# A change to a kernel

A Trainium2 kernel in raw Bass. Each change is traced through the code before it is run; then its result is given, and at the end why.

## The inputs

From the reference program:

~~~python
kernel_name = 'mk_macaron_d1_jaxref_r8_d6e7a3'
_drawn_inputs = setup_inputs
def setup_inputs(seed: int=0):
    np.random.seed(seed)
    _w = jnp.asarray
    def _L0_attn_setup():
        import jax, jax.numpy as jnp
        import numpy as np
        C = 128
        H = 16
        K = 2
        B, N = (4, 512)
        def _heads(t):
            shp = t.shape
            d = shp[-1] // H
            t = t.reshape(shp[:-1] + (H, d))
            return jnp.swapaxes(t, -2, -3)
        key = jax.random.key(seed)
        ks_ = jax.random.split(key, 12)
        s = 1.0 / np.sqrt(C)
        inp = {'x': jax.random.normal(ks_[0], (B, N, C), dtype=jnp.float32), 'Wq': jax.random.normal(ks_[1], (C, C), dtype=jnp.float32) * s, 'bq': jnp.zeros((C,), dtype=jnp.float32), 'Wk': jax.random.normal(ks_[2], (K, C, C), dtype=jnp.float32) * s, 'bk': jnp.zeros((K, C), dtype=jnp.float32), 'Wv': jax.random.normal(ks_[3], (K, C, C), dtype=jnp.float32) * s, 'bv': jnp.zeros((K, C), dtype=jnp.float32), 'Wo': jax.random.normal(ks_[4], (C, C), dtype=jnp.float32) * s, 'bo': jnp.zeros((C,), dtype=jnp.float32), 'ln_g': jnp.ones((C,), dtype=jnp.float32), 'ln_b': jnp.zeros((C,), dtype=jnp.float32)}
        return inp
    _L0_attn_in = _L0_attn_setup()
    def _L0_ffn_setup():
        import jax, jax.numpy as jnp
        import numpy as np
        B, T, DIM = (2, 256, 128)
        H, DH, E, K = (16, 64, 8, 2)
        key = jax.random.key(seed)
        ks = jax.random.split(key, 7)
        s = 0.02
        return {'x': jax.random.normal(ks[0], (B, T, DIM), jnp.float32), 'Wq': jax.random.normal(ks[1], (H, DH, DIM), jnp.float32) * s, 'Wk': jax.random.normal(ks[2], (H, DH, DIM), jnp.float32) * s, 'Wv': jax.random.normal(ks[3], (E, DH, DIM), jnp.float32) * s, 'Ws': jax.random.normal(ks[4], (H, E, DIM), jnp.float32) * s, 'Wd': jax.random.normal(ks[5], (H, E, DIM), jnp.float32) * s, 'Wo': jax.random.normal(ks[6], (E, DIM, DH), jnp.float32) * s}
    _L0_ffn_in = _L0_ffn_setup()
    _d = {'L0_attn_x': _L0_attn_in['x'], 'L0_attn_Wq': _L0_attn_in['Wq'], 'L0_attn_bq': _L0_attn_in['bq'], 'L0_attn_Wk': _L0_attn_in['Wk'], 'L0_attn_bk': _L0_attn_in['bk'], 'L0_attn_Wv': _L0_attn_in['Wv'], 'L0_attn_bv': _L0_attn_in['bv'], 'L0_attn_Wo': _L0_attn_in['Wo'], 'L0_attn_bo': _L0_attn_in['bo'], 'L0_attn_ln_g': _L0_attn_in['ln_g'], 'L0_attn_ln_b': _L0_attn_in['ln_b'], 'L0_ffn_Wq': _L0_ffn_in['Wq'], 'L0_ffn_Wk': _L0_ffn_in['Wk'], 'L0_ffn_Wv': _L0_ffn_in['Wv'], 'L0_ffn_Ws': _L0_ffn_in['Ws'], 'L0_ffn_Wd': _L0_ffn_in['Wd'], 'L0_ffn_Wo': _L0_ffn_in['Wo']}
    _x0 = _d['L0_attn_x']
    _d['L0_attn_x'] = jax.random.normal(jax.random.fold_in(jax.random.key(seed), 1), (32, 256, 128), dtype=_x0.dtype)
    del _x0
    return _d
def setup_inputs(seed=0):
    import zlib
    import numpy as np
    out = dict(_drawn_inputs(seed))
    spreads = {'L0_attn_bq': (0.0, 0.1),
     'L0_attn_bk': (0.0, 0.614),
     'L0_attn_bv': (0.0, 0.597),
     'L0_attn_bo': (0.0, 0.1),
     'L0_attn_ln_g': (1.0, 0.2),
     'L0_attn_ln_b': (0.0, 0.1)}
    factors = {'L0_ffn_Wq': 8.0,
     'L0_ffn_Wk': 8.0,
     'L0_ffn_Wv': 4.11,
     'L0_ffn_Ws': 5.856,
     'L0_ffn_Wd': 6.32,
     'L0_ffn_Wo': 4.148}
    for name, (base, spread) in spreads.items():
        noise = np.random.default_rng([zlib.crc32(name.encode()), seed]).standard_normal(out[name].shape)
        drawn = base * np.exp(spread * noise) if base else spread * noise
        out[name] = jnp.asarray(drawn.astype(out[name].dtype))
    for name, factor in factors.items():
        out[name] = (out[name] * factor).astype(out[name].dtype)
    return out
~~~

## The kernel

This version passes the check below. Parts that the changes do not touch are left out, as marked.

~~~python
from contextlib import ExitStack
import concourse.bass as bass
from concourse import mybir
F32 = mybir.dt.float32
F32R = mybir.dt.float32r
BF16 = mybir.dt.bfloat16
ALU = mybir.AluOpType
ACT = mybir.ActivationFunctionType
AX_X = mybir.AxisListType.X
P = 128
EPS = 1e-5
BANKS = 4
XRING = 10
LOWEST = -3.0e38
LEAD = 7
PICKS = 13
SHARES = 4
MASKS = 4
def macaron_kernel(nc, x, WqT, WkT, WvT, WgT, WoT, aWq, aWkv, aWo, b_q, b_kv, b_k, b_o, ln_g, ln_b,
                   ident_d, diagv_d, diago_d, ramp_d, heads_d, out):
    NSEQ, T, C = x.shape
    NT = T // P
    E, DH = WoT.shape[1], WoT.shape[0]
    H = WqT.shape[1] // DH
    QSCALE = float(DH) ** -0.5
    SSCALE = (1.0 / 512.0) ** 2
    assert C == P and 2 * DH == P and T == 2 * P and H == 16 and E == 8 and NSEQ >= LEAD
    ctx = ExitStack()
    with ctx:
        def sb(name, shape, dtype=F32):
            return ctx.enter_context(nc.sbuf_tensor(name, shape, dtype))
        def semaphore(name):
            return ctx.enter_context(nc.semaphore(name))
        def dram(name, shape):
            return nc.dram_tensor(name, shape, F32, kind="Internal").ap()
# ... lines 36 to 56 left out
        X = sb("X", [P, XRING, NT, C])
        XN = sb("XN", [P, NT, C])
        XT = sb("XT", [P, 4, 2, T], F32R)
        STAT = sb("STAT", [P, 3, NT, 6])
        MV = sb("MV", [P, 3, NT, 2])
        RSTD = sb("RSTD", [P, 3, NT])
        QK = sb("QK", [P, 2, 2, 2, T], F32R)
        NMAX = sb("NMAX", [P, 2, 2, NT])
        PB = sb("PB", [P, 2, 2, NT, T])
        PT = sb("PT", [P, 4, NT, T])
        SUM = sb("SUM", [P, 2, NT, H])
        V = sb("V", [P, 2, H, NT, DH])
        GS = sb("GS", [P, 2 * H * NT, E])
        GM = sb("GM", [P, 2 * H * NT, E])
        EQ = sb("EQ", [P, 2 * H * NT, E], BF16)
        FW = sb("FW", [P, 2 * H * NT, E], BF16)
        F1 = sb("F1", [P, 2 * H * NT, E], BF16)
        F2 = sb("F2", [P, 2 * H * NT, E], BF16)
        MAXV = sb("MAXV", [P, 2, 2 * H * NT])
        MAXR = sb("MAXR", [P, 2 * H * NT], BF16)
        SG = sb("SG", [P, 2, H * NT])
        T1 = sb("T1", [P, H * NT, E])
        T2 = sb("T2", [P, H * NT, E])
        MIX = sb("MIX", [P, E, NT, H])
        MASK = sb("MASK", [P, MASKS, H * NT, E], BF16)
        RSUM = sb("RSUM", [P, H * NT])
        MASKR = sb("MASKR", [P, H, NT, E])
        PJ = sb("PJ", [P, E, NT, DH])
        PR = sb("PR", [P, 8, NT * DH])
        MT = sb("MT", [P, 8, NT * H])
        BT = sb("BT", [P, 16, 8, H])
        VM = sb("VM", [P, 2, 4, 2, NT * DH])
        AO = sb("AO", [P, 2, 4 * NT * DH])
        AR = sb("AR", [P, 16, NT * DH])
        MASKT = sb("MASKT", [P, 16, NT * E])
        MB = sb("MB", [P, 32, E, 8])
        OT = sb("OT", [P, E, P])
        AXN = sb("AXN", [P, NT, C + 1])
        AXT = sb("AXT", [P, T])
        GRAM = sb("GRAM", [P, C + 1])
        GK = sb("GK", [P, 2 * C])
        KSUM = sb("KSUM", [P, 2])
        SV = sb("SV", [P, 2, C])
        S0 = sb("S0", [P, C])
        ST = sb("ST", [P, C])
        AQ = sb("AQ", [P, T])
        AA = sb("AA", [P, NT, C])
        AAN = sb("AAN", [P, NT, C])
        AAT = sb("AAT", [P, T])
# ... lines 106 to 110 left out
        psS = ctx.enter_context(nc.psum_tensor("psS", [P, 2, 2, NT, T], F32))
        psT = ctx.enter_context(nc.psum_tensor("psT", [P, BANKS, 512], F32))
# ... lines 113 to 115 left out
        raw_g = stage[:, 2 * H * DH + E * DH:2 * H * DH + E * DH + 2 * H * E]
        order = [(s, True) for s in range(LEAD)]
        for s in range(NSEQ):
            order.append((s, False))
            if s + LEAD < NSEQ:
                order.append((s + LEAD, True))
        NPASS = len(order)
        total = 4 * NPASS
        QUARTERS = range(-12, total + 6)
# ... lines 125 to 129 left out
        def runs(p):
            return 0 <= p < NPASS
        def attends(p):
            return runs(p) and order[p][1]
        def works(n):
            return 0 <= n < total
        def items_of(n):
            p, r = divmod(n, 4)
            items = []
            if r == 2 and runs(p + 1):
# ... lines 140 to 142 left out
            if r == 1 and runs(p - 2):
                items += [("output", p - 2, i) for i in range(2)]
            if works(n - 1):
                items.append(("product", n - 1))
            if r == 2 and runs(p - 1):
                items += [("expand", p - 1, b) for b in range(2)]
            if r == 2:
                if runs(p + 3):
                    items.append(("xturn", p + 3))
                if attends(p - 2):
                    items += [("attn_x", p - 2), ("attn_gram", p - 2)]
            if works(n + 1):
                items += [("qk", 2 * n + 2), ("qk", 2 * n + 3)]
            if r == 0:
# ... lines 157 to 167 left out
            if r == 3:
# ... lines 169 to 172 left out
                if attends(p - 2):
                    items.append(("attn_keys", p - 2))
            if works(n):
                items += [("turn", n, t) for t in (2, 3)]
            return items
# ... lines 178 to 181 left out
        s_const = semaphore("s_const")
        s_late = semaphore("s_late")
        s_x = [semaphore(f"s_x{i}") for i in range(XRING)]
        s_out = [semaphore(f"s_out{i}") for i in range(XRING)]
        s_full = [semaphore(f"s_full{i}") for i in range(BANKS)]
        s_free = [semaphore(f"s_free{i}") for i in range(BANKS)]
        s_turned = semaphore("s_turned")
        s_copied = [semaphore(f"s_copied{i}") for i in range(2)]
        s_value = [semaphore(f"s_value{i}") for i in range(2)]
        s_vw = [semaphore(f"s_vw{i}") for i in range(2)]
        s_aow = [semaphore(f"s_aow{i}") for i in range(2)]
        s_bt = [semaphore(f"s_bt{i}") for i in range(2)]
        s_mb = [semaphore(f"s_mb{i}") for i in range(2)]
        (s_whi, s_split, s_resid, s_power, s_score, s_max, s_exp, s_stat, s_rstd, s_xn, s_xhi,
         s_pick, s_share, s_sig, s_mixw, s_mt, s_pjw, s_pr, s_rsum, s_maskr, s_maskw, s_maskt, s_ar,
         s_astat, s_arstd, s_axn, s_bstat, s_brstd, s_bxn, s_qhi, s_st0, s_ksum, s_one, s_xa) = (semaphore(name) for name in (
             "s_whi", "s_split", "s_resid", "s_power", "s_score", "s_max", "s_exp", "s_stat", "s_rstd", "s_xn", "s_xhi",
             "s_pick", "s_share", "s_sig", "s_mixw", "s_mt", "s_pjw", "s_pr", "s_rsum", "s_maskr", "s_maskw", "s_maskt", "s_ar",
             "s_astat", "s_arstd", "s_axn", "s_bstat", "s_brstd", "s_bxn", "s_qhi", "s_st0", "s_ksum", "s_one", "s_xa"))
        def bank(*item):
            return psT[:, place[item] % BANKS, :]
        def wait_full(eng, *item):
            if item in place:
                eng.wait_ge(s_full[place[item] % BANKS], place[item] // BANKS + 1)
        def wait_freed(eng, *item):
            if item in place:
                eng.wait_ge(s_free[place[item] % BANKS], place[item] // BANKS + 1)
        def wait_vacant(eng, *item):
            if place[item] >= BANKS:
                eng.wait_ge(s_free[place[item] % BANKS], place[item] // BANKS)
        def full(*item):
            return s_full[place[item] % BANKS]
        def freed(*item):
            return s_free[place[item] % BANKS]
        def turned(n, t):
            return psS[:, 0, t].rearrange("p n t -> p (n t)") if t < 2 else bank("turn", n, t)
        def wait_turned(eng, n, t):
            if t < 2:
                eng.wait_ge(s_turned, 2 * n + t + 1)
            else:
                wait_full(eng, "turn", n, t)
        def was_turned(n, t):
            return s_turned if t < 2 else full("turn", n, t)
        def was_copied(n, t):
            return s_copied[t] if t < 2 else freed("turn", n, t)
        def wait_copied(eng, n, t):
            if t < 2:
                eng.wait_ge(s_copied[t], n + 1)
            else:
                wait_freed(eng, "turn", n, t)
        def wait_x(eng, p):
            s, first = order[p]
            if first:
                eng.wait_ge(s_x[s % XRING], 16 * (s // XRING + 1))
            else:
                eng.wait_ge(s_xa, s + 1)
        def x_of(p):
            return X[:, order[p][0] % XRING]
        def x_rows(t, s):
            return t[s].rearrange("(p n) c -> p (n c)", n=NT)
        block = ctx.enter_context(nc.Block())
        @block.sync
        def sync_program(eng):
# ... lines 245 to 256 left out
            def store_values(q, half):
                for a in range(2):
                    wait_freed(eng, "values", q, half, a)
                eng.dma_start(Vd[q % 2].rearrange("(k q x) -> q k x", q=P, x=NT * DH)[:, 8 * half:8 * half + 8, :],
                              VM[:, half].rearrange("p g a x -> p (g a) x")).then_inc(s_vw[half], 16)
            def load_values(q, half):
                rows = slice(64 * half, 64 * half + 64)
                eng.wait_ge(s_split, 4)
                eng.wait_ge(s_vw[half], 16 * (q + 1))
                wait_full(eng, "product", 4 * (q - 2) + 3)
                eng.dma_start(V[rows, q % 2].rearrange("p h n d -> p (h n d)"),
                              Vd[q % 2].rearrange("(p x) -> p x", p=P)[rows]).then_inc(s_value[q % 2], 16)
            for n in QUARTERS:
                p, r = divmod(n, 4)
                if r == 0 and runs(p):
                    load_values(p, 1)
# ... lines 273 to 314 left out
                if r == 3 and runs(p + 1):
                    store_values(p + 1, 1)
                if works(n - 1):
                    m = n - 1
                    wait_freed(eng, "product", m)
                    if m >= 8:
                        eng.wait_ge(s_ar, 16 * (m // 4 - 1))
# ... lines 322 to 334 left out
                if r == 3 and runs(p + 2):
                    q = p + 2
                    eng.wait_ge(s_share, SHARES * (q + 1))
                    if q >= 2:
                        eng.wait_ge(s_mt, 16 * (q - 1))
                    eng.dma_start(MIXd[q % 2].rearrange("(p x) -> p x", p=P),
                                  MIX[:, :, :, :].rearrange("p e n h -> p (e n h)")).then_inc(s_mixw, 16)
            for s in range(max(0, NSEQ - XRING), NSEQ):
                eng.wait_ge(s_out[s % XRING], 16 * (s // XRING + 1))
        @block.tensor
        def tensor_program(eng):
            def scores(n, ab):
                wait_freed(eng, "qk", 2 * n + ab)
                if n >= 1:
                    eng.wait_ge(s_exp, 8 * (n - 1) + 4 * ab + 4)
                if n >= 1 and ab == 0:
                    wait_copied(eng, n - 1, 0)
                    wait_copied(eng, n - 1, 1)
                for it in range(NT):
                    for term, (cq, ck) in enumerate(((0, 0), (0, 1), (1, 0))):
                        for j in range(2):
                            own = slice(64 * j, 64 * j + 64)
                            last = eng.matmul(psS[:, ab, j, it, :], QK[own, cq, ab, 0, it * P:(it + 1) * P], QK[own, ck, ab, 1, :],
                                              start=term == 0, stop=term == 2)
                last.then_inc(s_score)
            def values(q, half):
                wait_vacant(eng, "values", q, half, 0)
                wait_vacant(eng, "values", q, half, 1)
                eng.wait_ge(s_bt[half], q + 1)
                eng.wait_ge(s_pr, 16 * (q + 1))
                for k in range(8):
                    for u in range(2):
                        for a in range(2):
                            rows = slice(64 * a, 64 * a + 64)
                            last = eng.matmul(bank("values", q, half, a)[64 * u:64 * u + 64, k * DH:(k + 1) * DH],
                                              BT[rows, 8 * half + k, 4 * u:4 * u + 4].rearrange("p t h -> p (t h)"),
                                              PR[rows, 4 * half + k // NT, k % NT * DH:(k % NT + 1) * DH], start=True, stop=True)
                            if k == 7 and u == 1:
                                last.then_inc(full("values", q, half, a))
            def output(q):
                for i in range(2):
                    wait_vacant(eng, "output", q, i)
                    wait_freed(eng, "expand", q, i)
                eng.wait_ge(s_late, 16 * 15)
                for e in range(E):
                    for i in range(NT):
                        rows = slice(64 * i, 64 * i + 64)
                        last = eng.matmul(bank("output", q, i)[:, 0:C], OT[rows, e, :], wo[rows, e, :], start=e == 0, stop=e == E - 1)
                        if e == E - 1:
                            last.then_inc(full("output", q, i))
            def product(m):
                pm, r = divmod(m, 4)
                wait_vacant(eng, "product", m)
                if r == 0:
                    eng.wait_ge(s_value[pm % 2], 32 * (pm // 2 + 1))
                M = bank("product", m)
                for t in range(4):
                    wait_copied(eng, m, t)
                    for it in range(NT):
                        for jt in range(NT):
                            for u in range(2):
                                cols = slice(it * P + 64 * u, it * P + 64 * u + 64)
                                last = eng.matmul(M[64 * u:64 * u + 64, (t * NT + it) * DH:(t * NT + it + 1) * DH], PT[:, t, jt, cols],
                                                  V[:, pm % 2, 4 * r + t, jt, :], start=jt == 0, stop=jt == NT - 1)
                last.then_inc(full("product", m))
            def expand(q, b):
                wait_vacant(eng, "expand", q, b)
                if b == 0:
                    eng.wait_ge(s_ar, 16 * (q + 1))
                eng.wait_ge(s_mb[b], q + 1)
                for k in range(8):
                    for i in range(NT):
                        dst = bank("expand", q, b)[64 * i:64 * i + 64].rearrange("p (e k) -> p e k", e=E)
                        last = eng.matmul(dst[:, :, 8 * k:8 * k + 8], AR[:, 8 * b + k, i * DH:(i + 1) * DH], MB[:, 2 * (8 * b + k) + i, :, :],
                                          start=True, stop=True)
                last.then_inc(full("expand", q, b))
            def split_mm(dst, left, right):
                eng.matmul(dst, left(0), right(0), start=True, stop=False)
                eng.matmul(dst, left(0), right(1), start=False, stop=False)
                return eng.matmul(dst, left(1), right(0), start=False, stop=True)
            def project(m):
                q, i = divmod(m, 8)
                wait_vacant(eng, "qk", m)
                if i == 0:
                    eng.wait_ge(s_split, 4)
                    wait_freed(eng, "xturn", q)
                M = bank("qk", m)
                split_mm(M[:, 0:T], lambda c: wq[:, c, i * P:(i + 1) * P], lambda c: XT[:, q % 4, c, :])
                split_mm(M[:, T:2 * T], lambda c: wk[:, c, i * P:(i + 1) * P], lambda c: XT[:, q % 4, c, :]).then_inc(full("qk", m))
            def turn(n, t):
                ab, j = divmod(t, 2)
                if t >= 2:
                    wait_vacant(eng, "turn", n, t)
                eng.wait_ge(s_exp, 8 * n + 2 * t + 2)
                M = turned(n, t)
                for it in range(NT):
                    for jt in range(NT):
                        last = eng.transpose(M[:, jt * T + it * P:jt * T + (it + 1) * P], PB[:, ab, j, it, jt * P:(jt + 1) * P], ident[:, :])
                last.then_inc(was_turned(n, t))
            def turn_rows(dst, source):
                eng.transpose(dst[:, 0:P], source[:, 0, :], ident[:, :])
                return eng.transpose(dst[:, P:2 * P], source[:, 1, :], ident[:, :])
            for n in QUARTERS:
                p, r = divmod(n, 4)
                if works(n):
                    scores(n, 0)
                    scores(n, 1)
                if r == 2 and runs(p + 1):
                    values(p + 1, 0)
                if r == 3 and runs(p + 1):
                    values(p + 1, 1)
                if r == 1 and runs(p - 2):
                    output(p - 2)
                if works(n - 1):
                    product(n - 1)
                if r == 2 and runs(p - 1):
                    expand(p - 1, 0)
# ... lines 452 to 458 left out
                if r == 2 and attends(p - 2):
# ... lines 460 to 465 left out
                    for t in range(NT):
                        last = eng.matmul(bank("attn_gram", q)[:, 0:C + 1], AXN[:, t, 0:C], AXN[:, t, :], start=t == 0, stop=t == NT - 1)
                    last.then_inc(full("attn_gram", q))
                if works(n + 1):
                    project(2 * n + 2)
                    project(2 * n + 3)
# ... lines 472 to 475 left out
                if r == 0 and attends(p - 3):
                    q = p - 3
                    M = bank("attn_state", q)
                    wait_vacant(eng, "attn_state", q)
                    wait_freed(eng, "attn_keys", q)
                    for k in range(2):
                        last = eng.matmul(M[:, k * C:(k + 1) * C], GK[:, k * C:(k + 1) * C], awkv[:, (2 + k) * C:(3 + k) * C], start=True, stop=True)
                    last.then_inc(full("attn_state", q))
                    wait_vacant(eng, "attn_q", q)
                    wait_freed(eng, "attn_x", q)
                    eng.matmul(bank("attn_q", q)[:, 0:T], awq[:, :], AXT[:, :]).then_inc(full("attn_q", q))
                if r == 0 and attends(p - 4):
                    q = p - 4
                    M = bank("attn_w", q)
# ... lines 490 to 493 left out
                if r == 1 and attends(p - 3):
                    q = p - 3
                    M = bank("attn_out", q)
# ... lines 497 to 501 left out
                if r == 3 and runs(p + 3):
                    q = p + 3
                    M = bank("gates", q)
                    wait_vacant(eng, "gates", q)
                    eng.wait_ge(s_split, 4)
                    wait_freed(eng, "xturn", q)
                    for it in range(NT):
                        last = split_mm(M[:, it * T:(it + 1) * T], lambda c: XT[:, q % 4, c, it * P:(it + 1) * P], lambda c: wg[:, c, :])
                    last.then_inc(full("gates", q))
                if r == 3 and attends(p - 3):
                    q = p - 3
# ... lines 513 to 515 left out
                if r == 3 and attends(p - 2):
                    q = p - 2
                    M = bank("attn_keys", q)
                    eng.wait_ge(s_resid, 5)
                    wait_vacant(eng, "attn_keys", q)
                    wait_freed(eng, "attn_gram", q)
                    eng.matmul(M[:, 0:2 * C], GRAM[:, 0:C], awkv[:, 0:2 * C], start=True, stop=True)
                    for k in range(2):
                        last = eng.matmul(M[:, 2 * C + k:2 * C + k + 1], awkv[:, k * C:(k + 1) * C], GRAM[:, C:C + 1], start=True, stop=True)
                    last.then_inc(full("attn_keys", q))
                if works(n):
                    for t in range(4):
                        turn(n, t)
        @block.vector
        def vector_program(eng):
            rows = 2 * H * NT
            shape = [P, rows, E]
            def largest(k, values):
                eng.tensor_reduce(MAXV[:, k, :], values, AX_X, ALU.max).then_inc(s_pick)
            def equal(k, values, at):
                eng.wait_ge(s_pick, at)
                eng.tensor_tensor(EQ[:, :, :], values, MAXV[:, k, :].unsqueeze(2).to_broadcast(shape), ALU.is_equal).then_inc(s_pick)
            def weigh(at):
                eng.wait_ge(s_pick, at)
                eng.tensor_tensor(FW[:, :, :], EQ[:, :, :], rampb[:, :].unsqueeze(1).to_broadcast(shape), ALU.mult).then_inc(s_pick)
            def highest(at):
                eng.wait_ge(s_pick, at)
                eng.tensor_reduce(MAXR[:, :], FW[:, :, :], AX_X, ALU.max).then_inc(s_pick)
            def first(chosen, at):
                eng.wait_ge(s_pick, at)
                eng.tensor_tensor(chosen, FW[:, :, :], MAXR[:, :].unsqueeze(2).to_broadcast(shape), ALU.is_equal).then_inc(s_pick)
            def statistics(s, base, k, source):
                for t in range(NT):
                    eng.bn_stats(STAT[:, k, t, :], source[:, t, :]).then_inc(s)
                for t in range(NT):
                    eng.wait_ge(s, base + t + 1)
                    eng.bn_aggr(MV[:, k, t, :], STAT[:, k, t, :]).then_inc(s)
            for i, (weights, w) in enumerate(((raw_g, wg), (raw_q, wq), (raw_k, wk), (raw_v, wv))):
                eng.wait_ge(s_whi, i + 1)
                eng.scalar_tensor_tensor(w[:, 1, :], weights, QSCALE if i == 1 else 1.0, w[:, 0, :].bitcast(F32),
                                         ALU.mult, ALU.subtract).then_inc(s_split)
            eng.wait_ge(s_late, 16 * 15)
            eng.tensor_tensor(awq[:, :], awq[:, :], ident[:, :], ALU.add).then_inc(s_resid)
            for i in range(4):
                eng.tensor_tensor(awkv[:, i * C:(i + 1) * C], awkv[:, i * C:(i + 1) * C], ident[:, :], ALU.add).then_inc(s_resid)
            eng.tensor_copy(rampb[:, :], ramp[:, :]).then_inc(s_resid)
            eng.wait_ge(s_resid, 6)
            for n in QUARTERS:
                p, r = divmod(n, 4)
                q = p + 2
                at = PICKS * q
                if works(n):
                    for ab in range(2):
                        eng.wait_ge(s_score, 2 * n + ab + 1)
                        eng.tensor_reduce(NMAX[:, ab, :, :], psS[:, ab, :, :, :], AX_X, ALU.max, negate=True).then_inc(s_max)
                if r == 0 and runs(p - 1):
                    eng.wait_ge(s_exp, 32 * p)
                    if p >= 2:
                        eng.wait_ge(s_maskr, p - 1)
                    eng.reciprocal(RSUM[:, :], SUM[:, (p - 1) % 2].rearrange("p n h -> p (n h)")).then_inc(s_rsum)
                if r == 1 and runs(p - 2):
                    for it in range(NT):
                        xs = x_of(p - 2)[:, it, :]
                        wait_full(eng, "output", p - 2, it)
                        eng.scalar_tensor_tensor(xs, bank("output", p - 2, it)[:, 0:C], 0.5, xs, ALU.mult, ALU.add).then_inc(freed("output", p - 2, it))
                if r == 2 and attends(p - 3):
                    wait_freed(eng, "attn_out", p - 3)
                    statistics(s_bstat, 4 * nth[p - 3], 2, AA)
                if r == 1 and runs(p + 3):
                    wait_x(eng, p + 3)
                    statistics(s_stat, 4 * (p + 3), 0, x_of(p + 3))
                if r == 1 and runs(q):
                    highest(at + 3)
                    if q >= 1:
                        eng.wait_ge(s_share, SHARES * (q - 1) + 3)
                    first(F1[:, :, :], at + 4)
                if r == 2 and runs(q):
                    eng.wait_ge(s_pick, at + 6)
                    largest(1, GM[:, :, :])
                if r == 3 and runs(q):
# ... lines 596 to 598 left out
                    eng.tensor_scalar(SG[:, :, :], SG[:, :, :], 1.0, None, ALU.add).then_inc(s_pick)
                if works(n - 1):
                    m = n - 1
                    wait_full(eng, "product", m)
                    if m >= 2:
                        eng.wait_ge(s_aow[m % 2], 16 * (m // 2))
                    eng.tensor_copy(AO[:, m % 2, :], bank("product", m)).then_inc(freed("product", m))
                if r == 0 and runs(q):
                    wait_freed(eng, "gates", q)
# ... lines 608 to 618 left out
                if r == 2 and runs(p + 3):
                    dst = XT[:, (p + 3) % 4]
                    eng.wait_ge(s_xhi, p + 4)
                    eng.tensor_tensor(dst[:, 1, :], bank("xturn", p + 3)[:, 0:T], dst[:, 0, :].bitcast(F32), ALU.subtract).then_inc(freed("xturn", p + 3))
                if works(n + 1):
                    for ab in range(2):
                        m = 2 * n + 2 + ab
                        eng.wait_ge(s_qhi, m + 1)
                        eng.tensor_tensor(QK[:, 1, ab], bank("qk", m).rearrange("p (k t) -> p k t", k=2), QK[:, 0, ab].bitcast(F32), ALU.subtract).then_inc(freed("qk", m))
                if r == 2 and runs(q):
                    equal(1, GM[:, :, :], at + 7)
# ... lines 630 to 637 left out
                if r == 0 and attends(p - 3):
                    M = bank("attn_state", p - 3)
                    wait_full(eng, "attn_state", p - 3)
                    a = nth[p - 3]
                    for k in range(2):
                        eng.wait_ge(s_ksum, a + 1)
                        step = eng.scalar_tensor_tensor(SV[:, k, :], bkv[:, (2 + k) * C:(3 + k) * C], KSUM[:, k:k + 1], M[:, k * C:(k + 1) * C], ALU.mult, ALU.add)
                        step.then_inc(s_st0 if k == 0 else freed("attn_state", p - 3))
                    eng.wait_ge(s_st0, 3 * a + 1)
                    eng.scalar_tensor_tensor(S0[:, :], SV[:, 0, :], SSCALE, headmask[:, :], ALU.mult, ALU.mult).then_inc(s_st0)
                    eng.wait_ge(s_st0, 3 * a + 2)
                    wait_freed(eng, "attn_state", p - 3)
                    eng.tensor_tensor(ST[:, :], SV[:, 1, :], S0[:, :], ALU.mult).then_inc(s_st0)
                if r == 0 and attends(p - 4):
                    xs = x_of(p - 4).rearrange("p n c -> p (n c)")
                    wait_full(eng, "attn_w", p - 4)
                    eng.tensor_tensor(xs, bank("attn_w", p - 4)[:, 0:NT * C], xs, ALU.add).then_inc(freed("attn_w", p - 4))
                if r == 0 and runs(q):
                    weigh(at + 2)
                if r == 2 and runs(q):
                    weigh(at + 8)
                if r == 3 and attends(p - 2):
                    M = bank("attn_keys", p - 2)
                    wait_full(eng, "attn_keys", p - 2)
                    if nth[p - 2] > 0:
                        wait_full(eng, "attn_state", attn_pass[nth[p - 2] - 1])
                    eng.scalar_tensor_tensor(KSUM[:, :], bk[:, :], float(T), M[:, 2 * C:2 * C + 2], ALU.mult, ALU.add).then_inc(s_ksum)
                    wait_freed(eng, "attn_gram", p - 2)
                    eng.scalar_tensor_tensor(GK[:, :], bkv[:, 0:2 * C], GRAM[:, C:C + 1], M[:, 0:2 * C], ALU.mult, ALU.add).then_inc(freed("attn_keys", p - 2))
                if works(n):
                    for t in (3,):
                        wait_turned(eng, n, t)
                        wait_full(eng, "product", n - 1)
                        eng.tensor_copy(PT[:, t].rearrange("p n t -> p (n t)"), turned(n, t)).then_inc(was_copied(n, t))
        @block.scalar
        def scalar_program(eng):
            eng.dma_start(ident[:], ident_d).then_inc(s_const, 16)
            eng.dma_start(raw_k, WkT).then_inc(s_const, 16)
            eng.dma_start(raw_v, WvT).then_inc(s_const, 16)
            eng.wait_ge(s_const, 80)
            for weights, w in ((raw_g, wg), (raw_q, wq), (raw_k, wk), (raw_v, wv)):
                eng.activation(w[:, 0, :], weights, ACT.Copy, scale=QSCALE if w is wq else 1.0).then_inc(s_whi)
            def exponentials(n, ab, heads=(0, 1)):
                p, r = divmod(n, 4)
                eng.wait_ge(s_max, 2 * n + ab + 1)
                for j in heads:
                    t = 2 * ab + j
                    if n >= 1:
                        wait_turned(eng, n - 1, t)
                    if r == 0 and t == 0 and p >= 2:
                        eng.wait_ge(s_rsum, p - 1)
                    for it in range(NT):
                        eng.activation(PB[:, ab, j, it, :], psS[:, ab, j, it, :], ACT.Exp, bias=NMAX[:, ab, j, it:it + 1],
                                       accum_out=SUM[:, p % 2, it, 4 * r + t:4 * r + t + 1]).then_inc(s_exp)
            def rounded(n):
                for ab in range(2):
                    m = 2 * n + 2 + ab
                    wait_full(eng, "qk", m)
                    if n >= 0:
                        eng.wait_ge(s_score, 2 * n + ab + 1)
                    eng.activation(QK[:, 0, ab, :, :], bank("qk", m).rearrange("p (k t) -> p k t", k=2), ACT.Copy).then_inc(s_qhi)
            def copy_values(q, half):
                if q >= 1:
                    eng.wait_ge(s_vw[half], 16 * q)
                for a in range(2):
                    wait_full(eng, "values", q, half, a)
                    eng.activation(VM[:, half, :, a, :], bank("values", q, half, a).rearrange("p (g x) -> p g x", g=4), ACT.Copy).then_inc(freed("values", q, half, a))
            for n in QUARTERS:
                p, r = divmod(n, 4)
                if r == 3 and runs(p + 2):
                    q = p + 2
                    eng.wait_ge(s_pick, PICKS * q + 7)
                    if q >= 1:
                        eng.wait_ge(s_share, SHARES * (q - 1) + 3)
                    eng.activation(SG[:, :, :], MAXV[:, :, :].rearrange("p k (r g) -> p k g r", g=2)[:, :, 0, :], ACT.Exp, scale=-1.0).then_inc(s_sig)
                if works(n):
                    exponentials(n, 0)
                if r == 2 and runs(p + 1):
                    copy_values(p + 1, 0)
                if r == 3 and runs(p + 1):
                    copy_values(p + 1, 1)
                if r in (0, 3):
                    if works(n):
                        exponentials(n, 1, (0,))
                    if works(n + 1):
                        rounded(n)
                    if works(n):
                        exponentials(n, 1, (1,))
                else:
                    if works(n):
                        exponentials(n, 1)
                if r == 2 and runs(p + 3):
                    q = p + 3
                    wait_full(eng, "xturn", q)
                    if q >= 4:
                        wait_full(eng, "qk", 8 * (q - 4) + 7)
                        wait_full(eng, "expert", q - 4, 1)
                    eng.activation(XT[:, q % 4, 0, :], bank("xturn", q)[:, 0:T], ACT.Copy).then_inc(s_xhi)
                if r == 2 and attends(p - 2):
                    q = p - 2
                    wait_full(eng, "attn_x", q)
                    if nth[q] > 0:
                        wait_full(eng, "attn_q", attn_pass[nth[q] - 1])
                    eng.activation(AXT[:, :], bank("attn_x", q)[:, 0:T], ACT.Copy).then_inc(freed("attn_x", q))
                    wait_full(eng, "attn_gram", q)
                    if nth[q] > 0:
                        wait_full(eng, "attn_keys", attn_pass[nth[q] - 1])
                        wait_freed(eng, "attn_keys", attn_pass[nth[q] - 1])
                    eng.activation(GRAM[:, :], bank("attn_gram", q)[:, 0:C + 1], ACT.Copy).then_inc(freed("attn_gram", q))
                if r in (1, 2) and works(n + 1):
                    rounded(n)
                if r in (0, 1) and runs(p + 2):
                    q = p + 2
                    wait_full(eng, "expert", q, r)
                    if q >= 1:
                        eng.wait_ge(s_pjw, 16 * q)
                    eng.activation(PJ[:, :, r, :], bank("expert", q, r).rearrange("p (e d) -> p e d", e=E), ACT.Copy).then_inc(freed("expert", q, r))
                if r == 0 and attends(p - 3):
                    q = p - 3
                    wait_full(eng, "attn_q", q)
                    if nth[q] > 0:
                        wait_full(eng, "attn_out", attn_pass[nth[q] - 1])
                    eng.activation(AQ[:, :], bank("attn_q", q)[:, 0:T], ACT.Identity, bias=bq[:, 0:1]).then_inc(freed("attn_q", q))
                if r == 1 and attends(p - 3):
                    q = p - 3
                    wait_full(eng, "attn_out", q)
                    if nth[q] > 0:
                        eng.wait_ge(s_bxn, 2 * nth[q])
                    eng.activation(AA[:, :, :].rearrange("p n c -> p (n c)"), bank("attn_out", q)[:, 0:NT * C], ACT.Copy).then_inc(freed("attn_out", q))
                if r == 3 and runs(p + 3):
                    q = p + 3
                    wait_full(eng, "gates", q)
                    if q >= 1:
                        eng.wait_ge(s_pick, PICKS * (q - 1) + 6)
                    eng.activation(GS[:, :, :].rearrange("p r e -> p (r e)"), bank("gates", q), ACT.Copy).then_inc(freed("gates", q))
                if r == 3 and attends(p - 3):
                    q = p - 3
                    wait_full(eng, "attn_turn", q)
                    if nth[q] > 0:
                        wait_full(eng, "attn_w", attn_pass[nth[q] - 1])
                    eng.activation(AAT[:, :], bank("attn_turn", q)[:, 0:T], ACT.Identity, bias=lnb[:, 0:1], scale=lng[:, 0:1]).then_inc(freed("attn_turn", q))
                if works(n):
                    for t in (0, 1, 2):
                        wait_turned(eng, n, t)
                        wait_full(eng, "product", n - 1)
                        eng.activation(PT[:, t].rearrange("p n t -> p (n t)"), turned(n, t), ACT.Copy).then_inc(was_copied(n, t))
        @block.gpsimd
        def pool_program(eng):
            def normalise(s_from, base, s_mid, s_done, k, dst, source):
                eng.wait_ge(s_from, base + 4)
                eng.tensor_scalar(RSTD[:, k, :], MV[:, k, :, 1], EPS, None, ALU.add).then_inc(s_mid)
                eng.wait_ge(s_mid, base // 2 + 1)
                eng.tensor_tensor(RSTD[:, k, :], RSTD[:, k, :], power[:, :], ALU.pow).then_inc(s_mid)
                eng.wait_ge(s_mid, base // 2 + 2)
                for t in range(NT):
                    eng.tensor_scalar(dst[:, t, 0:C], source[:, t, :], MV[:, k, t, 0:1], RSTD[:, k, t:t + 1],
                                      ALU.subtract, ALU.mult).then_inc(s_done)
            def spread_mix(q, half):
                eng.wait_ge(s_mt, 16 * (q + 1))
                for a in range(2):
                    wait_full(eng, "values", q - 1, half, a)
                eng.tensor_tensor(BT[:, 8 * half:8 * half + 8], MT[:, 4 * half:4 * half + 4, :].rearrange("p g (n h) -> p (g n) h", n=NT).unsqueeze(2).to_broadcast([P, 8, 8, H]),
                                  diagv[:, :, :].unsqueeze(1).to_broadcast([P, 8, 8, H]), ALU.mult).then_inc(s_bt[half])
            def spread_mask(q, b):
                eng.wait_ge(s_maskt, 16 * (q + 1))
                wait_full(eng, "expand", q - 1, b)
                eng.tensor_tensor(MB[:, 16 * b:16 * b + 16].rearrange("p k e t -> p (k e) t"),
                                  MASKT[:, 8 * b:8 * b + 8, :].rearrange("p g x -> p (g x)").unsqueeze(2).to_broadcast([P, 16 * E, 8]),
                                  diago[:, :].unsqueeze(1).to_broadcast([P, 16 * E, 8]), ALU.mult).then_inc(s_mb[b])
            def of(t, kind):
                return t[:, :, :].rearrange("p (r k) e -> p k r e", k=2)[:, kind]
# ... lines 809 to 822 left out
            def scaled_mask(q):
                eng.wait_ge(s_rsum, q + 1)
                eng.wait_ge(s_share, SHARES * q + 1)
                if q >= 1:
                    eng.wait_ge(s_maskw, 16 * q)
                eng.tensor_tensor(MASKR[:, :, :, :].rearrange("p h n e -> p n h e"),
                                  MASK[:, q % MASKS].rearrange("p (n h) e -> p n h e", n=NT),
                                  RSUM[:, :].rearrange("p (n h) -> p n h", n=NT).unsqueeze(3).to_broadcast([P, NT, H, E]),
                                  ALU.mult).then_inc(s_maskr)
# ... lines 832 to 835 left out
            for n in QUARTERS:
                p, r = divmod(n, 4)
                if r == 0 and runs(p - 1):
                    scaled_mask(p - 1)
# ... lines 840 to 865 left out
def kernel(**inputs):
# ... lines 867 to 877 left out
    arrays = {
# ... lines 879 to 896 left out
        "ramp": np.broadcast_to(np.arange(e, 0, -1, dtype=np.float32), (P, e)),
        "heads": np.where(row // head == col // head, one, 0 * one),
    }
    arrays = {k: np.ascontiguousarray(v) for k, v in arrays.items()}
    nc = bacc.Bacc("TRN2", target_bir_lowering=False, num_devices=1)
    args = [nc.dram_tensor(f"in_{k}", v.shape, mybir.dt.from_np(v.dtype), kind="ExternalInput").ap()
            for k, v in arrays.items()]
    out = nc.dram_tensor("out", x.shape, F32, kind="ExternalOutput").ap()
# ... lines 905 to 908 left out
~~~

## The check

Each version is built for the chip and then run in the instruction-level simulator with its race detector on. The run must end, and the outputs must be finite and agree with the reference within bounds. A version can fail by a data race, a semaphore race, a deadlock, NaN or inf, wrong values, a read of memory that it has not written, or a refusal by the build. The simulator fills memory that was never written with NaN and refuses most reads of bytes that still belong to an earlier tile.

## Change 1, to the kernel above

~~~diff
--- before.py
+++ after.py
@@ -356,7 +356,8 @@
                             own = slice(64 * j, 64 * j + 64)
                             last = eng.matmul(psS[:, ab, j, it, :], QK[own, cq, ab, 0, it * P:(it + 1) * P], QK[own, ck, ab, 1, :],
                                               start=term == 0, stop=term == 2)
-                last.then_inc(s_score)
+                    if ab == 0 or it == NT - 1:
+                        last.then_inc(s_score)
             def values(q, half):
                 wait_vacant(eng, "values", q, half, 0)
                 wait_vacant(eng, "values", q, half, 1)
@@ -425,7 +426,7 @@
                 ab, j = divmod(t, 2)
                 if t >= 2:
                     wait_vacant(eng, "turn", n, t)
-                eng.wait_ge(s_exp, 8 * n + 2 * t + 2)
+                eng.wait_ge(s_exp, 8 * n + (3, 4, 6, 8)[t])
                 M = turned(n, t)
                 for it in range(NT):
                     for jt in range(NT):
@@ -565,9 +566,11 @@
                 q = p + 2
                 at = PICKS * q
                 if works(n):
-                    for ab in range(2):
-                        eng.wait_ge(s_score, 2 * n + ab + 1)
-                        eng.tensor_reduce(NMAX[:, ab, :, :], psS[:, ab, :, :, :], AX_X, ALU.max, negate=True).then_inc(s_max)
+                    for it in range(NT):
+                        eng.wait_ge(s_score, 3 * n + it + 1)
+                        eng.tensor_reduce(NMAX[:, 0, :, it], psS[:, 0, :, it, :], AX_X, ALU.max, negate=True).then_inc(s_max)
+                    eng.wait_ge(s_score, 3 * n + 3)
+                    eng.tensor_reduce(NMAX[:, 1, :, :], psS[:, 1, :, :, :], AX_X, ALU.max, negate=True).then_inc(s_max)
                 if r == 0 and runs(p - 1):
                     eng.wait_ge(s_exp, 32 * p)
                     if p >= 2:
@@ -664,11 +667,6 @@
                     eng.scalar_tensor_tensor(KSUM[:, :], bk[:, :], float(T), M[:, 2 * C:2 * C + 2], ALU.mult, ALU.add).then_inc(s_ksum)
                     wait_freed(eng, "attn_gram", p - 2)
                     eng.scalar_tensor_tensor(GK[:, :], bkv[:, 0:2 * C], GRAM[:, C:C + 1], M[:, 0:2 * C], ALU.mult, ALU.add).then_inc(freed("attn_keys", p - 2))
-                if works(n):
-                    for t in (3,):
-                        wait_turned(eng, n, t)
-                        wait_full(eng, "product", n - 1)
-                        eng.tensor_copy(PT[:, t].rearrange("p n t -> p (n t)"), turned(n, t)).then_inc(was_copied(n, t))
         @block.scalar
         def scalar_program(eng):
             eng.dma_start(ident[:], ident_d).then_inc(s_const, 16)
@@ -677,24 +675,34 @@
             eng.wait_ge(s_const, 80)
             for weights, w in ((raw_g, wg), (raw_q, wq), (raw_k, wk), (raw_v, wv)):
                 eng.activation(w[:, 0, :], weights, ACT.Copy, scale=QSCALE if w is wq else 1.0).then_inc(s_whi)
-            def exponentials(n, ab, heads=(0, 1)):
+            def exponential(n, ab, j, it):
                 p, r = divmod(n, 4)
-                eng.wait_ge(s_max, 2 * n + ab + 1)
-                for j in heads:
-                    t = 2 * ab + j
-                    if n >= 1:
-                        wait_turned(eng, n - 1, t)
-                    if r == 0 and t == 0 and p >= 2:
-                        eng.wait_ge(s_rsum, p - 1)
+                t = 2 * ab + j
+                eng.activation(PB[:, ab, j, it, :], psS[:, ab, j, it, :], ACT.Exp, bias=NMAX[:, ab, j, it:it + 1],
+                               accum_out=SUM[:, p % 2, it, 4 * r + t:4 * r + t + 1]).then_inc(s_exp)
+            def exponentials(n, ab):
+                p, r = divmod(n, 4)
+                if n >= 1:
+                    wait_turned(eng, n - 1, 2 * ab)
+                    wait_turned(eng, n - 1, 2 * ab + 1)
+                if r == 0 and ab == 0 and p >= 2:
+                    eng.wait_ge(s_rsum, p - 1)
+                if ab == 0:
                     for it in range(NT):
-                        eng.activation(PB[:, ab, j, it, :], psS[:, ab, j, it, :], ACT.Exp, bias=NMAX[:, ab, j, it:it + 1],
-                                       accum_out=SUM[:, p % 2, it, 4 * r + t:4 * r + t + 1]).then_inc(s_exp)
+                        eng.wait_ge(s_max, 3 * n + it + 1)
+                        for j in range(2):
+                            exponential(n, ab, j, it)
+                else:
+                    eng.wait_ge(s_max, 3 * n + 3)
+                    for j in range(2):
+                        for it in range(NT):
+                            exponential(n, ab, j, it)
             def rounded(n):
                 for ab in range(2):
                     m = 2 * n + 2 + ab
                     wait_full(eng, "qk", m)
                     if n >= 0:
-                        eng.wait_ge(s_score, 2 * n + ab + 1)
+                        eng.wait_ge(s_score, 3 * n + ab + 2)
                     eng.activation(QK[:, 0, ab, :, :], bank("qk", m).rearrange("p (k t) -> p k t", k=2), ACT.Copy).then_inc(s_qhi)
             def copy_values(q, half):
                 if q >= 1:
@@ -716,16 +724,8 @@
                     copy_values(p + 1, 0)
                 if r == 3 and runs(p + 1):
                     copy_values(p + 1, 1)
-                if r in (0, 3):
-                    if works(n):
-                        exponentials(n, 1, (0,))
-                    if works(n + 1):
-                        rounded(n)
-                    if works(n):
-                        exponentials(n, 1, (1,))
-                else:
-                    if works(n):
-                        exponentials(n, 1)
+                if works(n):
+                    exponentials(n, 1)
                 if r == 2 and runs(p + 3):
                     q = p + 3
                     wait_full(eng, "xturn", q)
@@ -744,7 +744,7 @@
                         wait_full(eng, "attn_keys", attn_pass[nth[q] - 1])
                         wait_freed(eng, "attn_keys", attn_pass[nth[q] - 1])
                     eng.activation(GRAM[:, :], bank("attn_gram", q)[:, 0:C + 1], ACT.Copy).then_inc(freed("attn_gram", q))
-                if r in (1, 2) and works(n + 1):
+                if works(n + 1):
                     rounded(n)
                 if r in (0, 1) and runs(p + 2):
                     q = p + 2
@@ -777,7 +777,7 @@
                         wait_full(eng, "attn_w", attn_pass[nth[q] - 1])
                     eng.activation(AAT[:, :], bank("attn_turn", q)[:, 0:T], ACT.Identity, bias=lnb[:, 0:1], scale=lng[:, 0:1]).then_inc(freed("attn_turn", q))
                 if works(n):
-                    for t in (0, 1, 2):
+                    for t in range(4):
                         wait_turned(eng, n, t)
                         wait_full(eng, "product", n - 1)
                         eng.activation(PT[:, t].rearrange("p n t -> p (n t)"), turned(n, t), ACT.Copy).then_inc(was_copied(n, t))
~~~

### Trace

1. The hunks, in order.
- `scores`: for `ab == 0`, `s_score` now rises after each `it`; for `ab == 1`, once. That is 3 per quarter instead of 2.
- `turn`: the `s_exp` threshold becomes `8 * n + (3, 4, 6, 8)[t]`.
- Vector: `NMAX[:, 0, :, it]` is reduced per `it` from `psS[:, 0, :, it, :]`, then `ab == 1` whole. `s_max` rises 3 per quarter.
- Vector: the copy of turn 3 into `PT[:, 3]` is removed.
- Scalar: `exponentials` runs it-major for `ab == 0` and j-major for `ab == 1`.
- Scalar: `rounded` waits for `3 * n + ab + 2`, and always runs after all the exponentials.
- Scalar: the copy loop covers t = 0..3.

2. `s_score` counts. Quarter n adds 3: (ab 0, it 0) gives 3n+1, (ab 0, it 1) gives 3n+2, and ab 1 gives 3n+3. At n = 0 the values are 1, 2, 3. At n = 10 they are 31, 32, 33. For the last quarter n = total-1 the final value is 3·total. Vector waits for `3 * n + it + 1` and `3 * n + 3`, which match. `rounded(n)` overwrites `QK[:, 0, ab]` after 3n+2 (ab 0 complete) or 3n+3 (ab 1 complete), so its write-after-read is covered. At n = -1 it skips the wait, as no scores have read `QK` yet. Only TensorE increments it, and its matmuls complete in program order.

3. `s_max` counts. Vector produces 3n+1, 3n+2, 3n+3; ScalarE waits for exactly those. Can `NMAX` be overwritten early? `scores(n, 0)` waits for `s_exp` at 8(n-1)+4, when all ab 0 exponentials of n-1 are done, and `scores(n, 1)` waits for 8n. The later reductions follow those scores. Writing column it = 1 while it = 0 is read touches disjoint SBUF bytes. Closed.

4. `s_exp` order in one quarter: (j0,it0)=1, (j1,it0)=2, (j0,it1)=3, (j1,it1)=4, then j0 of ab 1 at 5, 6 and j1 at 7, 8. Turn 0 needs both `it` of j0: 3. Turn 1 needs 4. Turn 2 needs 6, turn 3 needs 8. The tuple `(3, 4, 6, 8)` is exact. At 3, turn 0 overwrites `psS[:, 0, 0]` while the fourth exponential may still read `psS[:, 0, 1]`. Is that one bank? Each (ab, j) covers NT·T·4 = 2·256·4 = 2048 bytes, one whole bank, so these are banks 0 and 1. No collision there.

5. The same size raises a question for the early reduction. `psS[:, 0, 0, 0, :]` is bytes 0..1023 of bank 0 and `psS[:, 0, 0, 1, :]` is bytes 1024..2047 of the same bank. For j = 1 both halves lie in bank 1. The two `it` halves therefore share banks on all 128 partitions.

6. Run n = 0, ab 0. TensorE issues six matmuls for it = 0 (three terms by two j), and the last raises `s_score` to 1. With no wait between, it issues six for it = 1 into `psS[:, 0, j, 1, :]`, banks 0 and 1. Vector meets `eng.wait_ge(s_score, 3 * n + it + 1)` at 1 and reads `psS[:, 0, :, 0, :]`, banks 0 and 1. Does anything order the it = 1 writes with this read? The `scores` waits (`wait_freed` on qk, `s_exp`, `wait_copied`) all precede the loops. The only signal for it = 1 is `s_score` 2, which this reduction does not await. The bytes are disjoint, but the Trainium skill's PSUM page says two engines on one bank × quadrant at once raise a collision even at disjoint columns, and that colliding reads return wrong data. The reduction streams 512 elements while six 256-column matmuls run, so overlap is natural.

7. A second pair. After `s_max` = 1, ScalarE runs `exponential(n, 0, j, 0)`, reading banks 0 and 1, while Vector waits only for `s_score` 2 and then reads `psS[:, 0, :, 1, :]` in those banks. ScalarE does not wait for `s_max` 2 before these. Read against read collides too. Moreover ScalarE can be reading it = 0 while TensorE still writes it = 1 if the reduction finishes quickly. Before the change, the full `s_score` and `s_max` waits ordered both pairs.

8. `PB` and `SUM`. `exponentials(n, ab)` waits for turns 2ab and 2ab+1 of n-1 before either head, covering every overwritten `PB` half. The `s_rsum` wait stays before the first `SUM` write at r = 0, ab 0. The total per pass stays 32, so `eng.wait_ge(s_exp, 32 * p)` holds.

9. Moved `rounded`. At r = 0 or 3 it follows `exponentials(n, 1)`, which needs `s_max` 3n+3 and earlier turns. Vector makes that maximum at the top of the quarter, and TensorE issued both scores before `project`. No needed exponential waits for this quarter's project. TensorE's turns 2 and 3 wait for exponentials issued earlier on ScalarE. No cycle appears in the printed order.

10. Copy of turn 3. ScalarE waits `wait_turned(eng, n, t)` and for product n-1, whose matmuls last read `PT[:, 3]`. `product(n)` waits for `wait_copied` on all four. The bank release moves to ScalarE with its increment intact; the next user still waits for that release. The copy is PSUM to SBUF in fp32, legal.

11. Operands. `psS[:, 0, :, it, :]` is [P, 2, 256] with a contiguous last dim, and `NMAX[:, 0, :, it]` is [P, 2] with step 2; the Trainium skill names no bar to either. Left-out lines of the vector, sync and pool programs could hold further `s_score` or `s_max` waits; none is assumed.

12. Counts, overwrites and queue order hold. The one fault is the split of ab 0 by `it`, which lies inside a bank: TensorE writes it = 1 while Vector reads it = 0, from n = 0 on, followed by Vector against ScalarE. The forecast is a PSUM bank conflict reported as a race. The remaining doubt is whether the detector works on bytes alone, since the bytes are ordered properly.

Verdict before the run: it fails with a data race (chance of passing: 27 in 100).

### Result

The version failed with a data race.

~~~text
PsumBankConflict: PSUM bank conflict (core 0): DVE READ(psS) and the earlier PE WRITE(psS) both use PSUM bank 0, partitions 0-31, and nothing orders them: the earlier instruction is PE instruction #123 and engine DVE is only synchronized with PE instructions through #118.
Prior Instruction I-3750 :  PE Matmult out=[dt.float32@psS_set+256:[[2048, 128], [1, 256]]] in=[dt.float32r@QK_set+256:[[2048, 64], [1, 256]], dt.float32r@QK_set+1152:[[2048, 64], [1, 128]]] start_tensor_calc=False stop_tensor_calc=True tile_size=(64, 128) tile_position=(0, 0) 
Current Instruction I-41068 : DVE TensorReduce wait:S[s_score]>=1 out=[dt.float32@NMAX_set:[[8, 128], [2, 2]]] in=[dt.float32@psS_set:[[2048, 128], [512, 2], [1, 256]]] op=AluOpType.max axis=AxisListType.X negate=True  update:S[s_max]++1
~~~

## Trying a fix

Step 6 found it: I-41068, released by s_score>=1, reads psS from offset 0 while I-3750 writes psS+256, the it = 1 half of bank 0; PE is known through #118, not #123. Splitting by head j, which owns a bank, also separates step 7's pair.

~~~diff
--- before.py
+++ after.py
@@ -351,12 +351,12 @@
                     wait_copied(eng, n - 1, 0)
                     wait_copied(eng, n - 1, 1)
-                for it in range(NT):
-                    for term, (cq, ck) in enumerate(((0, 0), (0, 1), (1, 0))):
-                        for j in range(2):
-                            own = slice(64 * j, 64 * j + 64)
-                            last = eng.matmul(psS[:, ab, j, it, :], QK[own, cq, ab, 0, it * P:(it + 1) * P], QK[own, ck, ab, 1, :],
-                                              start=term == 0, stop=term == 2)
-                    if ab == 0 or it == NT - 1:
-                        last.then_inc(s_score)
+                for heads in (((0,), (1,)) if ab == 0 else ((0, 1),)):
+                    for it in range(NT):
+                        for term, (cq, ck) in enumerate(((0, 0), (0, 1), (1, 0))):
+                            for j in heads:
+                                own = slice(64 * j, 64 * j + 64)
+                                last = eng.matmul(psS[:, ab, j, it, :], QK[own, cq, ab, 0, it * P:(it + 1) * P], QK[own, ck, ab, 1, :],
+                                                  start=term == 0, stop=term == 2)
+                    last.then_inc(s_score)
             def values(q, half):
                 wait_vacant(eng, "values", q, half, 0)
@@ -567,7 +567,7 @@
                 at = PICKS * q
                 if works(n):
-                    for it in range(NT):
-                        eng.wait_ge(s_score, 3 * n + it + 1)
-                        eng.tensor_reduce(NMAX[:, 0, :, it], psS[:, 0, :, it, :], AX_X, ALU.max, negate=True).then_inc(s_max)
+                    for j in range(2):
+                        eng.wait_ge(s_score, 3 * n + j + 1)
+                        eng.tensor_reduce(NMAX[:, 0, j, :], psS[:, 0, j, :, :], AX_X, ALU.max, negate=True).then_inc(s_max)
                     eng.wait_ge(s_score, 3 * n + 3)
                     eng.tensor_reduce(NMAX[:, 1, :, :], psS[:, 1, :, :, :], AX_X, ALU.max, negate=True).then_inc(s_max)
@@ -689,7 +689,7 @@
                     eng.wait_ge(s_rsum, p - 1)
                 if ab == 0:
-                    for it in range(NT):
-                        eng.wait_ge(s_max, 3 * n + it + 1)
-                        for j in range(2):
+                    for j in range(2):
+                        eng.wait_ge(s_max, 3 * n + j + 1)
+                        for it in range(NT):
                             exponential(n, ab, j, it)
                 else:
~~~

Each early reduction and its exponentials now touch one finished bank while PE or DVE works in the other. Counts stay at three per quarter; accumulation groups in a bank run one after another. Turn 0 needs exponentials 1 and 2, so its threshold 3 remains safe. The main risk is a second fault in the moved `rounded` or turn 3 copy, or a left-out wait on the old counts; both look unlikely. Chance of passing: 88 in 100.

The patched version passed the check.

The run passed, and the patch cures the fault: each early read now waits for a whole bank. It was not run on a chip. For ab 0 it gives up the split by `it` and the interleaving of the two heads' matmuls. The kept threshold 3 makes turn 0 await one exponential of j = 1 that it does not need; 2 would do there. No hunk was run alone.

## Why change 1 failed

The deciding rule is on the Trainium skill's PSUM page: different engines on one bank × quadrant must be ordered, disjoint columns included. Before the change, one `s_score` increment after all ab 0 matmuls and one maximum over both heads gave that order. A chip would be harmed if the accesses overlap: the page gives a collision error and wrong read data.

The trace in hindsight. The forecast was right. Step 6, built on the bank arithmetic of step 5, decided it and named the reported pair. The result settles the doubt in step 12: the detector checks accesses by bank, not by bytes alone. The second fault in step 7, Vector's `it = 1` reduction against ScalarE's `it = 0` exponentials, follows from the waits but was not run to a report. The patched version does not have it, since there Vector reduces bank 1 while ScalarE reads bank 0. Step 11 left unseen waits open and assumed none.

To carry over. When a PSUM handoff between engines is split to start earlier, compute the bytes of each piece: a semaphore per piece is enough only if the pieces lie in different banks (or different quadrants), because disjoint columns of one bank still collide.
